# A change to a kernel

A Trainium2 kernel in Tile for eight cores. Each change is traced through the code before it is run; then its result is given, and at the end why.

## The inputs

From the reference program:

~~~python
kernel_name = 'mk_macaron_d1_jaxref_r8_f5131b'
~~~

The reference program's inputs, by name, type and shape, before any split over the cores:

~~~text
L0_attn_hidden_states: bfloat16 [4, 512, 256]
L0_attn_w_qkv: bfloat16 [768, 256]
L0_attn_w_o: bfloat16 [256, 256]
L0_ffn_Wg: bfloat16 [256, 8]
L0_ffn_w1: bfloat16 [8, 256, 1024]
L0_ffn_w2: bfloat16 [8, 1024, 256]
~~~

## The kernel

This version passes the check below. Parts that the changes do not touch are left out, as marked.

~~~python
import ml_dtypes
import numpy as np
import concourse.bass as bass
import concourse.tile as tile
from concourse import mybir
from concourse.libnrt import (
    CoreAddress,
    get_dma_mask_from_physical,
    logical_to_physical_core_id,
)
F32 = mybir.dt.float32
BF = mybir.dt.bfloat16
ALU = mybir.AluOpType
AF = mybir.ActivationFunctionType
AX = mybir.AxisListType
E = 8
NS = 88
TS = 7 * NS
PIECES = [(q, min(128, TS - q)) for q in range(0, TS, 128)] + [(TS, NS)]
CAP = 640.0
NEG = -30000.0
def input_shard_spec():
    return {"L0_attn_hidden_states": (("core_a", "core_b"), None, None)}
def _tables():
# ... lines 25 to 41 left out
    for c in range(8):
        b, h = c // 2, c % 2
        own = [4 * b + h, 4 * b + 3 - h]
        glob = [4 * (r // 2) + (r % 2 if t == 0 else 3 - r % 2) for r in range(8) for t in range(2)]
        for t in range(2):
            core[c, :, t * 16 : (t + 1) * 16] = [
                float(g < own[t] and not (t == 1 and g == own[0])) for g in glob
            ]
        core[c, :, 32] = h
        core[c, :, 33] = 1 - h
        core[c, :, 34] = 0.0 if h else NEG
        core[c, :, 35] = NEG if h else 0.0
        core[c, :, 36] = -((p % 32) == 16).astype(np.float32)
        core[c, :, 37] = p
        core[c, :, 38] = p + 128
        core[c, :, 39] = 1e-5
    return bf.astype(ml_dtypes.bfloat16), core
def _route(arm, rank):
    dst = logical_to_physical_core_id(arm.logical - arm.logical % 8 + rank, arm.node_id_4)
    a = CoreAddress.from_physical(dst)
    return dict(pid=a.pnc, routing_id=a.rid, dma_engine_mask=get_dma_mask_from_physical(arm.pa.phys, dst))
def kernel(tc: tile.TileContext, ins: dict, outs: list) -> None:
    nc = tc.nc
# ... lines 65 to 67 left out
    wg_d = ins["L0_ffn_Wg"]
    w1_d = ins["L0_ffn_w1"]
    w2_d = ins["L0_ffn_w2"]
    out = outs[0]
    tb_np, core_np = _tables()
    tb_d = nc.inline_tensor(tb_np, name="tb")
    core_d = nc.inline_tensor(core_np, name="coretab")
    V, S, P, G = nc.vector, nc.scalar, nc.tensor, nc.gpsimd
    from contextlib import ExitStack
    with ExitStack() as st:
        const = st.enter_context(tc.sbuf_pool(name="const", bufs=1))
        wk = st.enter_context(tc.sbuf_pool(name="wk", bufs=2))
        ps = st.enter_context(tc.psum_pool(name="ps", bufs=1))
        turns = {}
        def bank(ring, shape, dt):
            k = turns[ring] = turns.get(ring, -1) + 1
            return ps.tile(shape, dt, tag=f"A{ring[k % len(ring)]}", bufs=1, name="pA")
        def pA(shape, dt=F32):
            return bank((0, 1, 2, 3, 4, 5), shape, dt)
        pA6 = pA
        def pM(shape, dt=F32):
            return bank((0, 1, 2), shape, dt)
        def pX(shape, dt=F32):
            return bank((3, 4, 5), shape, dt)
        def pC(shape, dt=F32):
            return ps.tile(shape, dt, tag="C", bufs=2, name="pC")
        fin = const.tile([128, 8, 2, 256], BF, name="fin")
        cntR = [const.tile([1, 8, 16], F32, name=f"cntR{i}") for i in range(2)]
        recvT = const.tile([128, 2, 256], BF, name="recvT")
        wB = [const.tile([128, 2048], BF, name=f"wB{e}") for e in range(E)]
        cc = st.enter_context(
            tc.collective(
                replica_groups=[list(range(8))],
                shared_outs=[fin[:], cntR[0][:], cntR[1][:], recvT[:]] + [w[:] for w in wB[2:]],
                sems=19,
            )
        )
        S.preload_act_table_set("natural_log_exp_and_others")
        pid = nc.sync.partition_id()
        h = pid % 2
        xt = const.tile([128, 2, 256], BF, name="xt")
        nc.sync.dma_start(xt[:, 0, :], x_d[0, bass.ds(h * 128, 128), :])
        nc.sync.dma_start(xt[:, 1, :], x_d[0, bass.ds(384 - h * 128, 128), :])
        tb = const.tile([128, tb_np.shape[1]], BF, name="tb")
        nc.scalar.dma_start(tb[:], tb_d[:, :])
        wg = const.tile([128, 2, E], BF, name="wg")
        nc.scalar.dma_start(wg[:], wg_d[:, :].rearrange("(c p) e -> p c e", p=128))
        ct = const.tile([128, 44], F32, name="ct")
        wA = [const.tile([128, 2048], BF, name=f"wA{e}") for e in range(E)]
        w1 = [[w[e][:, 0:1024].rearrange("p (c f) -> p c f", c=2) for w in (wA, wB)] for e in range(E)]
        w2 = [[w[e][:, 1024:2048].rearrange("p (k d) -> p k d", k=4) for w in (wA, wB)] for e in range(E)]
        wqkv = const.tile([128, 6, 256], BF, name="wqkv")
        wo = const.tile([128, 2, 256], BF, name="wo")
        loads = []
        def load(eng, e, own, hh):
            half = hh if own == 0 else 1 - hh
            loads.append(eng.dma_start(w1[e][own], w1_d[e, :, bass.ds(half * 512, 512)].rearrange("(c p) f -> p c f", p=128)))
            loads.append(eng.dma_start(w2[e][own], w2_d[e, bass.ds(half * 512, 512), :].rearrange("(k p) d -> p k d", p=128)))
        load(nc.sync, 0, 0, h)
        load(nc.sync, 0, 1, h)
        load(nc.sync, 1, 0, h)
        nc.sync.dma_start(ct[:], core_d[bass.ds(pid, 1), :, :].rearrange("o p f -> (o p) f"))
        load(nc.sync, 2, 0, h)
        load(nc.sync, 1, 1, h)
        for e in range(3, E):
            load(nc.sync, e, 0, h)
        for k in range(12, len(loads)):
            tc.add_manual_dep(
                loads[k].ins,
                loads[k - 3].ins.name,
                mybir.DependencyInfo(mybir.DependencyClass.Sync, mybir.DependencyReason.DATA),
                reason="leave the queues free for the sends",
            )
        def load_attention(after):
            for d in (
                nc.sync.dma_start(wqkv[:], wqkv_d[:, :].rearrange("(a p) f -> p a f", p=128)),
                nc.sync.dma_start(wo[:], wo_d[:, :].rearrange("(a p) f -> p a f", p=128)),
            ):
                tc.add_manual_dep(
                    d.ins,
                    after.ins.name,
                    mybir.DependencyInfo(mybir.DependencyClass.Sync, mybir.DependencyReason.DATA),
                    reason="behind the expert weights",
                )
        def send_weights(es):
            for arm in tc.SwitchCoreId([mybir.EngineType.Pool], n=128):
                rt = _route(arm, (arm.logical % 8) ^ 1)
                parts = [(e, k, slice(k * 1024, (k + 1) * 1024)) for e in es for k in range(2)]
                for e, k, R in parts:
                    cc.remote_dma(wB[e][:, R], wA[e][:, R], remote_sem=cc.sems[(5 if k == 0 else 11) + e], **rt)
                for e, k, R in parts:
                    cc.wait_inc(cc.sems[(5 if k == 0 else 11) + e], bin(rt["dma_engine_mask"]).count("1"), acquire=[wB[e][:, R]])
        ident = tb[:, 0:128]
        A0 = tb[:, 128:256]
        tri = tb[:, 256:384]
        iota = [tb[:, 384 + t * NS : 384 + (t + 1) * NS] for t in range(2)]
        iota4 = const.tile([128, 2, NS, 4], BF, name="iota4")
        for t in range(2):
            S.copy(iota4[:, t, :, :], iota[t].unsqueeze(2).to_broadcast([128, NS, 4]))
        o = 384 + 2 * NS
        nones = tb[:, o : o + 128]
        ones = tb[:, o + 128 : o + 256]
        eps = const.tile([128, 1], F32, name="eps")
        own_ = const.tile([128, 2, 1], F32, name="own")
        with tc.manual_schedule(engines={mybir.EngineType.DVE}):
            V.memset(eps[:], 1e-5)
            vown = 1 - nc.vector.partition_id() % 2
            V.memset(own_[:, bass.ds(vown, 1), :], 1.0)
        limit = const.tile([1, 1], F32, name="limit")
        V.memset(limit[:], 256.0 - NS)
        onesf = const.tile([1, 128], F32, name="onesf")
        V.memset(onesf[:], 1.0)
        ncs = const.tile([128, E], F32, name="ncs")
# ... lines 181 to 184 left out
        wgc = const.tile([128, 2, E], BF, name="wgc")
        V.scalar_tensor_tensor(wgc[:], ncs[:].unsqueeze(1).to_broadcast([128, 2, E]), 1.0 / 256, wg[:], ALU.mult, ALU.add)
        wogc = const.tile([128, 2, E], BF, name="wogc")
        lgx = const.tile([128, 2, E], F32, name="lgx")
        std1 = const.tile([128, 2], F32, name="std1")
        wqp = const.tile([128, 2, 4, 128], BF, name="wqp")
        wkp = const.tile([128, 2, 4, 128], BF, name="wkp")
        wvT = const.tile([128, 2, 256], BF, name="wvT")
        woT = const.tile([128, 2, 256], BF, name="woT")
        va = const.tile([128, 4, 16, 17], BF, name="va")
        Mp = const.tile([128, 4, 4, 4, 32], BF, name="Mp")
        rep = [const.tile([128, 2, 8], F32, name=f"rep{i}") for i in range(2)]
# ... lines 197 to 202 left out
        def order(first, then):
            tc.add_manual_dep(
                then.ins,
                first.ins.name,
                mybir.DependencyInfo(mybir.DependencyClass.NoSync, mybir.DependencyReason.DATA),
                reason="program order",
            )
        def warm(n, first=None):
            if n:
                pw = pA([128, 512])
                for _ in range(n):
                    m = P.matmul(pw[:], lhsT=wqp[:, 0, 0, :], rhs=wqp[:, 0, :, :], start=True, stop=True)
                    if first is not None:
                        order(first, m)
        def stats():
            mv = wk.tile([128, 2, 2], F32, name="mv")
            rs = wk.tile([128, 2], F32, name="rs")
            def one(t, src):
                stt = wk.tile([128, 6], F32, name="stt")
                V.bn_stats(stt[:], src)
                V.bn_aggr(mv[:, t, :], stt[:])
                S.activation(rs[:, t : t + 1], mv[:, t, 1:2], AF.Ln, bias=eps)
                S.activation(rs[:, t : t + 1], rs[:, t : t + 1], AF.Exp, scale=-0.5)
            return mv, rs, one
        def normalise(t, src, dst, mv, rs):
            return V.tensor_scalar(dst[:, t, :], src[:, t, :], mv[:, t, 0:1], rs[:, t : t + 1], ALU.subtract, ALU.mult)
        def transpose_tile(t, src, dst, copy):
            pt = pA([128, 2, 128], BF)
            for c in range(2):
                P.transpose(pt[:, c, :], src[:, t, c * 128 : (c + 1) * 128], ident)
            copy(dst[:, :, t * 128 : (t + 1) * 128], pt[:])
        def moe_start():
            xT = wk.tile([128, 2, 256], BF, name="xT")
            plg = pC([128, 2, E])
            lg = wk.tile([128, 2, E], F32, name="lg")
            mv, rs, one = stats()
            plast = [None]
            def tile_(t, xb, src):
                transpose_tile(t, xb, xT, S.copy)
                for c in range(2):
                    plast[0] = P.matmul(plg[:, t, :], lhsT=xT[:, c, t * 128 : (t + 1) * 128], rhs=wg[:, c, :], start=c == 0, stop=c == 1)
                one(t, src)
                V.scalar_tensor_tensor(lg[:, t, :], ncs[:], mv[:, t, 0:1], plg[:, t, :], ALU.mult, ALU.add)
            return lg, mv, rs, tile_, plast
        def select(i, lg):
            mx = wk.tile([128, 2, 8], F32, name="mx")
            lgr = wk.tile([128, 2, E], F32, name="lgr")
            un = wk.tile([128, 2, E], BF, name="un")
            def top2():
                V.tensor_copy(rep[i][:, :, 0:2], mx[:, :, 0:2])
                for t in range(2):
                    V.match_replace(lgr[:, t, :], rep[i][:, t, :], lg[:, t, :], -3.0e38)
                return V.tensor_scalar(un[:], lgr[:], -2.9e38, None, ALU.is_gt)
            return mx, un, top2
        def rank(i, start, hot, fill):
            lg, mv, rs, xn, mx, un = start
            pcum = pA([128, 2, E])
            P.matmul(pcum[:, 0, :], lhsT=A0, rhs=un[:, 0, :], start=True, stop=True)
            P.matmul(pcum[:, 1, :], lhsT=A0, rhs=un[:, 1, :], start=True, stop=False)
            P.matmul(pcum[:, 1, :], lhsT=nones, rhs=un[:, 0, :], start=False, stop=True)
            pcnt = pC([1, 3, E])
            P.matmul(pcnt[:, 0:2, :], lhsT=nones[:, 0:1], rhs=un[:], start=True, stop=True)
            for t in range(2):
                counted = P.matmul(pcnt[:, 2, :], lhsT=nones[:, 0:1], rhs=un[:, t, :], start=t == 0, stop=t == 1)
            hot(counted)
            fill[0]()
            rk = wk.tile([128, 2, E], BF, name="rk")
            V.tensor_copy(rk[:], pcum[:])
            cnt = const.tile([1, 16], F32, name=f"cnt{i}")
            S.activation(cnt[:], pcnt[:, 0:2, :].rearrange("p t e -> p (t e)"), AF.Copy, bias=128.0)
            over = const.tile([1, E + 1], F32, name=f"over{i}")
            S.activation(over[:, 0:E], pcnt[:, 2, :], AF.Relu, bias=limit[:], accum_out=over[:, E : E + 1])
            Gh = wk.tile([128, 2, 2, NS, 4], BF, name="Gh", bufs=1)
            for q in range(2):
                for t in range(2):
                    onehot = V.tensor_tensor(
                        Gh[:, t, q, :, :],
                        iota4[:, t, :, :],
                        rk[:, t, q * 4 : q * 4 + 4].unsqueeze(1).to_broadcast([128, NS, 4]),
                        ALU.is_equal,
                    )
                if q == 0:
                    fill[1]()
            return lg, mx, rs, xn, rk, Gh, cnt, over, onehot
        def moe(i, finish, hooks, ranked, resid=None):
            lg, mx, rs, xn, rk, Gh, cnt, over, onehot = ranked
            flag = nc.values_load(over[:, E : E + 1].bitcast(mybir.dt.int32))
            inc = cc.remote_dma_broadcast_einops(cntR[i][:], cnt[:], remote_sem=cc.sems[i], repeat="R p f -> S p R f")
            cc.wait_inc(cc.sems[i], inc, acquire=[cntR[i][:]])
            W = V if i == 0 else G
            if "sends" in hooks:
                hooks["sends"]()
            xg = wk.tile([128, 2, E, NS], BF, name="xg", bufs=1)
            for q in range(2):
                for c in range(2):
                    pg = pA([128, NS, 4])
                    for t in range(2):
                        P.matmul(pg[:], lhsT=xn[:, t, c * 128 : (c + 1) * 128], rhs=Gh[:, t, q, :, :], start=t == 0, stop=t == 1)
                    if c == 0:
                        S.copy(xg[:, c, q * 4 : q * 4 + 4, :], pg[:].rearrange("p s e -> p e s"))
                    else:
                        V.tensor_copy(xg[:, c, q * 4 : q * 4 + 4, :], pg[:].rearrange("p s e -> p e s"))
            ex = wk.tile([128, 2, E], F32, name="ex")
            sm = wk.tile([128, 2], F32, name="sm")
            W.tensor_tensor(ex[:], lg[:], mx[:, :, 0:1].to_broadcast([128, 2, E]), ALU.subtract)
            for t in range(2):
                S.activation(ex[:, t, :], ex[:, t, :], AF.Exp, scale=rs[:, t : t + 1], accum_out=sm[:, t : t + 1])
            gate = wk.tile([128, 2, E], F32, name="gate")
            lpos = wk.tile([128, 2, E], F32, name="lpos")
            gpos = wk.tile([128, 2, E], F32, name="gpos")
            pr = wk.tile([1, 2, E, 16], F32, name="pr")
            def gates():
                order(onehot, V.reciprocal(sm[:], sm[:]))
                W.tensor_tensor(gate[:], ex[:], sm[:].unsqueeze(2).to_broadcast([128, 2, E]), ALU.mult)
                W.tensor_scalar(gate[:], gate[:], 0.5, None, ALU.mult)
                W.tensor_tensor(lpos[:], rk[:], ct[:, 37:39].unsqueeze(2).to_broadcast([128, 2, E]), ALU.add)
                for t in range(2):
                    W.tensor_tensor(
                        pr[:, t, :, :],
                        cntR[i][:].rearrange("o r (t e) -> o e (r t)", e=E),
                        ct[0:1, t * 16 : (t + 1) * 16].unsqueeze(1).to_broadcast([1, E, 16]),
                        ALU.mult,
                    )
            NP = len(PIECES)
            ysb = [wk.tile([128, 256], BF, name=f"ysb{p}", bufs=1) for p in range(NP)]
            GT = wk.tile([128, 2, NP, 128], BF, name="GT", bufs=1)
            yT = wk.tile([128, 2, TS], BF, name="yT", bufs=1)
            hTs = {}
            last = [None]
            def up(e, hf):
                if hf == 0:
                    hTs[e] = wk.tile([128, 8, NS], BF, name="hT", bufs=3)
                ph = pA([128, 4, NS])
                for f in range(4):
                    for c in range(2):
                        P.matmul(ph[:, f, :], lhsT=w1[e][hf][:, c, f * 128 : f * 128 + 128], rhs=xg[:, c, e, :], start=c == 0, stop=c == 1)
                if hf == 0:
                    S.activation(hTs[e][:, 0:4, :], ph[:], AF.Relu)
                else:
                    V.tensor_scalar(hTs[e][:, 4:8, :], ph[:], 0.0, None, ALU.max)
            def down(e):
                py = pA([128, 2, NS])
                for c in range(2):
                    for f in range(8):
                        P.matmul(py[:, c, :], lhsT=w2[e][f // 4][:, f % 4, c * 128 : (c + 1) * 128], rhs=hTs[e][:, f, :], start=f == 0, stop=f == 7)
                last[0] = S.copy(yT[:, :, e * NS : (e + 1) * NS], py[:])
            def turn(p):
                q, n = PIECES[p]
                py = pA([128, 2, 128], BF)
                for c in range(2):
                    P.transpose(py[0:n, c, :], yT[:, c, q : q + n], ident)
                V.tensor_copy(ysb[p][0:n, :], py[0:n, :, :].rearrange("s c d -> s (c d)"))
            def down_last(e):
                py = pA([NS, 256])
                for f in range(8):
                    P.matmul(py[:], lhsT=hTs[e][:, f, :], rhs=w2[e][f // 4][:, f % 4, :], start=f == 0, stop=f == 7)
                S.copy(ysb[NP - 1][0:NS, :], py[:])
            acc = [None, None]
            Gw = wk.tile([128, 2, E, NS], BF, name="Gw", bufs=1)
            def weights():
                off = wk.tile([1, 16], F32, name="off")
                V.tensor_reduce(off[:], pr[:].rearrange("o t e k -> o (t e) k"), AX.X, ALU.add)
                poff = pA([128, 2, E])
                P.matmul(poff[:].rearrange("p t e -> p (t e)"), lhsT=onesf[:], rhs=off[:], start=True, stop=True)
                V.tensor_tensor(gpos[:], poff[:], lpos[:], ALU.add)
                V.scalar_tensor_tensor(gate[:], gpos[:], CAP, gate[:], ALU.is_lt, ALU.mult)
            def gweights(t, q):
                Q = slice(q * 4, q * 4 + 4)
                if i == 0:
                    for e in range(q * 4, q * 4 + 4):
                        S.activation(Gw[:, t, e, :], Gh[:, t, q, :, e - q * 4], AF.Copy, scale=gate[:, t, e : e + 1])
                    return
                W.tensor_tensor(Gw[:, t, Q, :], Gh[:, t, q, :, :].rearrange("p s e -> p e s"), gate[:, t, Q].unsqueeze(2).to_broadcast([128, 4, NS]), ALU.mult)
            def gtrans(t, ps_):
                pgt = pA([128, len(ps_), 128], BF)
                G2 = Gw[:, t, :, :].rearrange("p e s -> p (e s)")
                n = 128 if ps_[-1] < NP - 1 else NS
                for j, p in enumerate(ps_):
                    q = PIECES[p][0]
                    P.transpose(pgt[0:n, j, :], G2[:, q : q + n], ident)
                S.copy(GT[0:n, t, ps_[0] : ps_[-1] + 1, :], pgt[0:n, :, :])
            def combine(p):
                n = PIECES[p][1]
                for t in range(2):
                    if acc[t] is None:
                        acc[t] = pC([128, 256])
                        if resid is not None:
                            P.matmul(acc[t][:], lhsT=ident, rhs=resid[:, t, :], start=True, stop=False)
                    P.matmul(acc[t][:], lhsT=GT[0:n, t, p, :], rhs=ysb[p][0:n, :], start=p == 0 and resid is None, stop=p == NP - 1)
            def overflow():
                with tc.If(flag > 0):
                    xnT = wk.tile([128, 2, 256], BF, name="xnT", bufs=1)
                    for t in range(2):
                        transpose_tile(t, xn, xnT, S.copy)
                    mk = wk.tile([128, 2, E], F32, name="mk", bufs=1)
                    V.tensor_scalar(mk[:], lpos[:], NS - 0.5, None, ALU.is_gt)
                    V.tensor_tensor(mk[:], mk[:], gate[:], ALU.mult)
                    ov = wk.tile([1, E], F32, name="ov", bufs=1)
                    V.scalar_tensor_tensor(ov[:], iota[0][0:1, 0:E], 1.0 / 1024, over[:, 0:E], ALU.mult, ALU.add)
                    om = wk.tile([1, 8], F32, name="om", bufs=1)
                    oi = wk.tile([1, 8], mybir.dt.uint32, name="oi", bufs=1)
                    V.max(om[:], ov[:])
                    V.max_index(oi[:], om[:], ov[:])
                    og = wk.tile([1, E], F32, name="og", bufs=1)
                    oc = wk.tile([1, 1], F32, name="oc", bufs=1)
                    on = wk.tile([1, 1], mybir.dt.int32, name="on", bufs=1)
                    V.tensor_scalar(og[:], over[:, 0:E], 0.5, None, ALU.is_gt)
                    V.tensor_reduce(oc[:], og[:], AX.X, ALU.add)
                    V.tensor_copy(on[:], oc[:])
                    count = nc.values_load(on[:], min_val=0, max_val=E)
                    with tc.For_i(0, count, 1) as k:
                        e = nc.values_load(
                            oi[:, bass.ds(k, 1)].bitcast(mybir.dt.int32),
                            engines=[mybir.EngineType.SP, mybir.EngineType.DVE],
                            min_val=0,
                            max_val=E - 1,
                        )
                        u1 = wk.tile([128, 2, 1024], BF, name="u1", bufs=1)
                        u2 = wk.tile([128, 8, 256], BF, name="u2", bufs=1)
                        nc.sync.dma_start(u1[:], w1_d[bass.ds(e, 1), :, :].rearrange("o (c p) f -> p (o c) f", p=128))
                        nc.sync.dma_start(u2[:], w2_d[bass.ds(e, 1), :, :].rearrange("o (k p) d -> p (o k) d", p=128))
                        me = wk.tile([128, 2], F32, name="me", bufs=1)
                        V.tensor_copy(me[:].unsqueeze(2), mk[:, :, bass.ds(e, 1)])
                        hO = wk.tile([128, 8, 256], BF, name="hO", bufs=1)
                        for q in range(4):
                            ph = pA([128, 2, 256])
                            for f in range(2):
                                for c in range(2):
                                    P.matmul(ph[:, f, :], lhsT=u1[:, c, (q * 2 + f) * 128 : (q * 2 + f + 1) * 128], rhs=xnT[:, c, :], start=c == 0, stop=c == 1)
                            S.activation(hO[:, q * 2 : q * 2 + 2, :], ph[:], AF.Relu)
                        for t in range(2):
                            py = pA([128, 256])
                            for f in range(8):
                                P.matmul(py[:], lhsT=hO[:, f, t * 128 : (t + 1) * 128], rhs=u2[:, f, :], start=f == 0, stop=f == 7)
                            yO = wk.tile([128, 256], BF, name="yO", bufs=1)
                            S.activation(yO[:], py[:], AF.Copy, scale=me[:, t : t + 1])
                            P.matmul(acc[t][:], lhsT=ident, rhs=yO[:], start=False, stop=True, skip_group_check=True)
            late = i == 0
            GW, TA, TB, C0 = (2, 3, 5, 5) if late else (0, 2, 3, 4)
            todo = []
            done = 0
            up(0, 0)
            up(0, 1)
            for e in range(E):
                if e + 1 < E:
                    up(e + 1, 0)
                    if not late:
                        up(e + 1, 1)
                if e == 0:
                    gates()
                if e >= C0:
                    for p in todo:
                        combine(p)
                    todo = []
                while done < NP - 1 and PIECES[done][0] + PIECES[done][1] <= e * NS:
                    turn(done)
                    todo.append(done)
                    done += 1
                if e + 1 < E:
                    down(e)
                else:
                    down_last(e)
                if late and e + 1 < E:
                    up(e + 1, 1)
                if e == GW:
                    weights()
                    gweights(0, 0)
                    if not late:
                        gweights(1, 0)
                        gweights(0, 1)
                        gweights(1, 1)
                elif late and GW < e < GW + 4:
                    gweights(*[None, (1, 0), (0, 1), (1, 1)][e - GW])
                if e == TA:
                    gtrans(0, [0, 1])
                    gtrans(1, [0, 1])
                if e == TB:
                    gtrans(0, [2, 3, 4])
                    gtrans(1, [2, 3, 4])
                    gtrans(0, [5])
                    gtrans(1, [5])
                if e in hooks:
                    hooks[e](last[0])
            for p in todo:
                combine(p)
            combine(NP - 1)
            overflow()
            for t in range(2):
                finish(t, acc[t])
        def attn_weights(js, pA=pA):
            for j in js:
                dst = (wqp, wkp, wvT, woT)[j]
                pt = pA([128, 2, 256], BF)
                for c in range(2):
                    for a in range(2):
                        src = wo[:, a, :] if j == 3 else wqkv[:, j * 2 + a, :]
                        P.transpose(pt[:, c, a * 128 : (a + 1) * 128], src[:, c * 128 : (c + 1) * 128], ident)
                if j < 2:
                    dv = dst[:].rearrange("p c g (r j) -> p (c g r) j", j=32)[:, :, 0:16]
                    sv = pt[:].rearrange("p c (n j) -> p (c n) j", j=16)
                    if j == 0:
                        S.mul(dv, sv, 0.25)
                    else:
                        S.copy(dv, sv)
                else:
                    S.copy(dst[:], pt[:])
        x1 = const.tile([128, 2, 256], F32, name="x1")
        mv1, rs1, one1 = stats()
        def fin1(t, acc):
            one1(t, acc[:])
            S.copy(x1[:, t, :], acc[:])
        with tc.manual_schedule(engines={mybir.EngineType.Pool}):
            start = moe_start()
            lg0, mv0, rs0, tile0, plast0 = start
            for t in range(2):
                tile0(t, xt, xt[:, t, :])
            mx0, un0, top2 = select(0, lg0)
            for t in range(2):
                V.max(mx0[:, t, :], lg0[:, t, :])
            sel = top2()
            xn0 = wk.tile([128, 2, 256], BF, name="xn")
            for t in range(2):
                order(sel, normalise(t, xt, xn0, mv0, rs0))
            warm(3, plast0[0])
            ranked0 = rank(0, (lg0, mv0, rs0, xn0, mx0, un0), lambda m: warm(2, m), (lambda: None,) * 2)
            moe(0, fin1, {"sends": lambda: send_weights(range(2, E)), 5: load_attention}, ranked0, xt)
        xn1 = const.tile([128, 2, 256], BF, name="xn1")
        xn1T = const.tile([128, 2, 256], BF, name="xn1T")
        lo, hi = (0, 1), (2, 3)
        def bias(rs_, pool=None):
            pb = {}
            for r in rs_:
                pb[r] = (pool or pA)([128, 4, 128])
                P.matmul(pb[r][:], lhsT=ident, rhs=tri.unsqueeze(1).to_broadcast([128, 4, 128]), start=True, stop=False, skip_group_check=True)
            return pb
        attn_weights((0, 1))
        pb0 = bias(lo, pC)
        warm(4)
        for t in range(2):
            normalise(t, x1, xn1, mv1, rs1)
            transpose_tile(t, xn1, xn1T, S.copy if t == 0 else V.tensor_copy)
        attn_weights((2, 3))
        for arm in tc.SwitchCoreId([mybir.EngineType.Pool], n=128):
            rt = _route(arm, (arm.logical % 8) ^ 1)
            cc.remote_dma(recvT[:], xn1T[:], remote_sem=cc.sems[2], **rt)
            cc.wait_inc(cc.sems[2], bin(rt["dma_engine_mask"]).count("1"), acquire=[recvT[:]])
        qT = const.tile([128, 4, 256], BF, name="qT")
        kT = const.tile([128, 4, 4, 128], BF, name="kT")
        negone = ct[:, 36:37]
        def kproj(half, gg, pA=pA):
            srcT = xn1T if half == 0 else recvT
            pk = pA([128, 2, 256])
            for g2 in range(2):
                for c in range(2):
                    P.matmul(pk[:, g2, :], lhsT=wkp[:, c, gg * 2 + g2, :], rhs=srcT[:, c, :], start=c == 0, stop=c == 1)
            dk = kT[:, gg * 2 : gg * 2 + 2, half * 2 : half * 2 + 2, :].rearrange("p g t k -> p g (t k)")
            if half == 0:
                V.tensor_scalar(dk, pk[:], negone, None, ALU.add)
            else:
                S.activation(dk, pk[:], AF.Identity, bias=negone)
        def vproj(half, pA=pA):
            srcT = xn1T if half == 0 else recvT
            pv = pA([128, 2, 256])
            for t in range(2):
                for c in range(2):
                    P.matmul(pv[:, t, :], lhsT=srcT[:, c, t * 128 : (t + 1) * 128], rhs=wvT[:, c, :], start=c == 0, stop=c == 1)
            S.copy(va[:, half * 2 : half * 2 + 2, :, 0:16], pv[:].rearrange("p t (n j) -> p t n j", j=16))
        def qproj(gg):
            pq = pA([128, 2, 256])
            for g2 in range(2):
                for c in range(2):
                    P.matmul(pq[:, g2, :], lhsT=wqp[:, c, gg * 2 + g2, :], rhs=xn1T[:, c, :], start=c == 0, stop=c == 1)
            S.copy(qT[:, gg * 2 : gg * 2 + 2, :], pq[:])
        for gg in range(2):
            kproj(0, gg)
            qproj(gg)
        X_, Y_ = slice(0, 128), slice(128, 256)
        mT = const.tile([128, 4, 4], F32, name="mT")
        qV = const.tile([128, 4, 128], BF, name="qV")
        kV = const.tile([128, 4, 128], BF, name="kV")
        vaV = const.tile([128, 16, 17], BF, name="vaV")
# ... lines 584 to 587 left out
        def sbank(r, masked, pool=pM):
            if masked:
                return bias((r,), pool)[r]
            return pool([128, 4, 128])
        def run(*jobs, idle=None):
            if idle is not None:
                idle = idle[jobs[0][1] // 2]
            for g in range(4):
                for pb, r, lq, kt_, masked in jobs:
                    R = slice(32 * r, 32 * r + 32)
                    P.matmul(pb[:, g, :], lhsT=lq(R, g), rhs=kt_(R, g), start=not masked, stop=(g == 3) if masked else True, skip_group_check=masked)
                if idle is not None:
                    R = slice(64, 96) if jobs[0][1] < 2 else slice(0, 32)
                    P.matmul(idle.bank[:, 272:400], lhsT=wqp[R, 0, 0, :], rhs=wqp[R, 0, 1, :], start=True, stop=True, skip_group_check=True)
        def top(pb, dst, r):
            V.tensor_reduce(dst(r), pb[:], AX.X, ALU.max)
        def turn_max(n, hot=0, with_=None):
            bank_ = pM([128, 512])
            if with_:
                with_(bank_)
            pm = bank_[:, 0:256].bitcast(BF).rearrange("p (g k) -> p g k", g=4)
            for _ in range(hot):
                P.matmul(bank_[:, 288:512], lhsT=wqp[:, 0, 0, :], rhs=wqp[:, 0, :, :].rearrange("p g r -> p (g r)")[:, 0:224], start=True, stop=True, skip_group_check=True)
            for g in range(4):
                P.transpose(pm[:, g, :], Mp[:, n, g, :, :].rearrange("p r j -> p (r j)"), ident)
            return pm
        def qaug(n, pm, src):
            dst = const.tile([128, 4, 128], BF, name=f"qa{n}")
            V.tensor_tensor(dst[:], pm, src, ALU.add)
            return dst
        def xjob(r, kt_, qa):
            return (pX([128, 4, 128]), r, kt_, lambda R, g: qa[R, g, :], False)
        def expo(job, masked):
            PT = wk.tile([128, 4, 128], BF, name="PT", bufs=12)
            S.activation(PT[:], job[0][:], AF.Exp)
            if masked:
                G.affine_select(PT[:], PT[:], pattern=[[0, 4], [1, 128]], compare_op=ALU.is_ge, fill=0.0, base=0, channel_multiplier=-1)
            return PT
        def pv(o, r, *pts):
            for g in range(4):
                hd = 4 * g + r
                for n, (PT, vr) in enumerate(pts):
                    P.matmul(o.o[:, hd, :], lhsT=PT[:, g, :], rhs=vr(hd), start=n == 0, stop=n == len(pts) - 1)
        class Acc:
            def __init__(self, pool=pC):
                self.bank = pool([128, 512])
                self.o = self.bank[:, 0:272].rearrange("p (n j) -> p n j", j=17)
            def hot(self, n):
                for _ in range(n):
                    P.matmul(self.bank[:, 272:512], lhsT=wqp[:, 0, 0, :], rhs=wqp[:, 0, :, :].rearrange("p g r -> p (g r)")[:, 0:240], start=True, stop=True, skip_group_check=True)
        def kt(n):
            return lambda R, g: kT[R, g, n, :]
        def qt(sl):
            return lambda R, g: qT[R, g, sl]
        def vrow(n):
            return lambda hd: va[:, n, hd, :]
        def mdst(n):
            return lambda r: Mp[:, n, :, r, 16]
# ... lines 646 to 648 left out
        oS = const.tile([128, 2, 272], F32, name="oS")
        oS4 = [oS[:, t, :].rearrange("p (n j) -> p n j", j=17) for t in range(2)]
        oW = const.tile([128, 16, 17], F32, name="oW")
        alV = const.tile([128, 1, 4, 4], F32, name="alV")
        mX = const.tile([128, 4, 4], F32, name="mX")
        al = const.tile([128, 4, 4, 4], F32, name="al")
        ET = mybir.EngineType
        def scaled(eng, dst, src, al_):
            eng.tensor_tensor(dst, src, al_.rearrange("p g r -> p (g r)").unsqueeze(2).to_broadcast([128, 16, 17]), ALU.mult)
        vV = lambda hd: vaV[:, hd, :]
        with tc.manual_schedule(engines={ET.PE, ET.DVE, ET.Activation, ET.Pool}):
# ... lines 660 to 684 left out
            def early(bank_):
                for n in range(2):
                    lx = bank_[:, 256 + n * E : 256 + (n + 1) * E]
                    wx = bank_[:, 256 + (n + 2) * E : 256 + (n + 3) * E]
                    for c in range(2):
                        P.matmul(lx, lhsT=xn1T[:, c, n * 128 : (n + 1) * 128], rhs=wgc[:, c, :], start=c == 0, stop=c == 1, skip_group_check=True)
                    for c in range(2):
                        P.matmul(wx, lhsT=wo[:, c, n * 128 : (n + 1) * 128], rhs=wgc[:, c, :], start=c == 0, stop=c == 1, skip_group_check=True)
                    parts.append((lx, wx))
# ... lines 694 to 709 left out
            hots = iter((1, 1, 1, 1, 0, 1, 0, 0, 1, 1))
            def step(r, sb, lq, kS, masked, dst, kX, qa, xmask, res):
                jx = xjob(r ^ 1, kX, qa)
                run((sb, r, lq, kS, masked), jx, idle=(oY, oX))
                oY.hot(next(hots))
                res[r ^ 1] = expo(jx, xmask)
                return lambda: top(sb, dst, r)
# ... lines 717 to 738 left out
            def pair(rs_, kX, qa, res, idle, pools=(pX, pX)):
                j = {r: (pool([128, 4, 128]), r, kX, lambda R, g: qa[R, g, :], False) for r, pool in zip(rs_, pools)}
                run(*j.values(), idle=idle)
                for r in rs_:
                    res[r] = expo(j[r], False)
# ... lines 744 to 776 left out
            attn = const.tile([128, 2, 256], BF, name="attn")
            rc = const.tile([128, 2, 16], F32, name="rc")
            attnT = const.tile([128, 2, 256], BF, name="attnT")
            x2 = const.tile([128, 2, 256], F32, name="x2")
            x2b = const.tile([128, 2, 256], BF, name="x2b")
            mv2, rs2, one2 = stats()
            lg2 = wk.tile([128, 2, E], F32, name="lg")
            xn2 = wk.tile([128, 2, 256], BF, name="xn")
            mx2, un2, top2 = select(1, lg2)
            pos, plg = [None, None], [None, None]
            def attend(t):
                V.reciprocal(rc[:, t, :], oS4[t][:, :, 16])
                V.tensor_tensor(
                    attn[:, t, :].rearrange("p (n j) -> p n j", j=16), oS4[t][:, :, 0:16], rc[:, t, :].unsqueeze(2).to_broadcast([128, 16, 16]), ALU.mult
                )
                transpose_tile(t, attn, attnT, S.copy)
            def project(t):
                plg[t] = pC([128, E])
                pos[t] = pA([128, 256])
                for c in range(2):
                    P.matmul(plg[t][:], lhsT=attnT[:, c, t * 128 : (t + 1) * 128], rhs=wogc[:, c, :], start=c == 0, stop=c == 1)
                for c in range(2):
                    m = P.matmul(pos[t][:], lhsT=attnT[:, c, t * 128 : (t + 1) * 128], rhs=woT[:, c, :], start=c == 0, stop=c == 1)
                return m
            def logits2(t):
                V.tensor_tensor(lg2[:, t, :], plg[t][:], lgx[:, t, :], ALU.add)
            def residual(t):
                V.tensor_tensor(x2b[:, t, :], pos[t][:], x1[:, t, :], ALU.add)
                one2(t, x2b[:, t, :])
            turns[(0, 1, 2, 3, 4, 5)] = 2
            idle = pA([128, 512])
            def hot(n):
                for _ in range(n):
                    P.matmul(idle[:, 0:240], lhsT=wqp[:, 0, 0, :], rhs=wqp[:, 0, :, :].rearrange("p g r -> p (g r)")[:, 0:240], start=True, stop=True)
# ... lines 811 to 827 left out
            def fill0():
                one2(1, x2b[:, 1, :])
                normalise(0, x2b, xn2, mv2, rs2)
# ... lines 831 to 835 left out
        def fin2(t, acc):
            V.tensor_tensor(fin[:, 0, t, :], acc[:], x2[:, t, :], ALU.add)
            for arm in tc.SwitchCoreId([mybir.EngineType.Pool], n=128):
                r = arm.logical % 8
                if r:
                    cc.remote_dma(fin[:, r, t, :], fin[:, 0, t, :], remote_sem=cc.sems[3 + t], **_route(arm, 0))
                else:
                    tot = 0
                    for q in range(1, 8):
                        src = logical_to_physical_core_id(arm.logical + q, arm.node_id_4)
                        tot += bin(get_dma_mask_from_physical(src, arm.pa.phys)).count("1")
                    cc.wait_inc(cc.sems[3 + t], tot, acquire=[fin[:, :, t, :]])
        moe(1, fin2, {}, ranked2)
        ov = out[:, :, :].rearrange("b (t p) d -> p b t d", p=128)
# ... lines 850 to 855 left out
~~~

## The check

Each version is built for the chip and then run in the instruction-level simulator with its race detector on. The run must end, and the outputs must be finite and agree with the reference within bounds. A version can fail by a data race, a semaphore race, a deadlock, NaN or inf, wrong values, a read of memory that it has not written, or a refusal by the build. The simulator fills memory that was never written with NaN and refuses most reads of bytes that still belong to an earlier tile. Tile gives a tile its slot at its first write; tiles of one tag take their slots in the order in which the code first writes them, while other ready work may be reordered; a deadlock over slots is found when the kernel is built. The race detector takes semaphore waits and drains, with what follows from them, as order. Queue order serves between TensorE's matmuls and transposes, except in the row-tile case below; on another engine it does not order a compute instruction's write after an earlier compute instruction's read, whatever the distance. It also counts as data races, when nothing orders them, two engines on one PSUM bank and 32-partition quadrant, reads included; two matmuls from different row tiles of one tiling mode into one bank and quadrant; and two Pool instructions in which different Q7 cores both read or both write the same 16 partitions, the cores being counted from each operand's start partition. A wait on an engine's compute instruction covers its earlier compute instructions. Most reads of SBUF or PSUM bytes last written under another tensor's name are refused, padding included.

## Change 1, to the kernel above

~~~diff
--- before.py
+++ after.py
@@ -98,8 +98,8 @@
         cc = st.enter_context(
             tc.collective(
                 replica_groups=[list(range(8))],
-                shared_outs=[fin[:], cntR[0][:], cntR[1][:], recvT[:]] + [w[:] for w in wB[2:]],
-                sems=19,
+                shared_outs=[fin[:], cntR[0][:], cntR[1][:], recvT[:]] + [w[:] for w in wB],
+                sems=21,
             )
         )
         S.preload_act_table_set("natural_log_exp_and_others")
@@ -119,19 +119,14 @@
         wqkv = const.tile([128, 6, 256], BF, name="wqkv")
         wo = const.tile([128, 2, 256], BF, name="wo")
         loads = []
-        def load(eng, e, own, hh):
-            half = hh if own == 0 else 1 - hh
-            loads.append(eng.dma_start(w1[e][own], w1_d[e, :, bass.ds(half * 512, 512)].rearrange("(c p) f -> p c f", p=128)))
-            loads.append(eng.dma_start(w2[e][own], w2_d[e, bass.ds(half * 512, 512), :].rearrange("(k p) d -> p k d", p=128)))
-        load(nc.sync, 0, 0, h)
-        load(nc.sync, 0, 1, h)
-        load(nc.sync, 1, 0, h)
+        def load(e):
+            loads.append(nc.sync.dma_start(w1[e][0], w1_d[e, :, bass.ds(h * 512, 512)].rearrange("(c p) f -> p c f", p=128)))
+            loads.append(nc.sync.dma_start(w2[e][0], w2_d[e, bass.ds(h * 512, 512), :].rearrange("(k p) d -> p k d", p=128)))
+        load(0)
         nc.sync.dma_start(ct[:], core_d[bass.ds(pid, 1), :, :].rearrange("o p f -> (o p) f"))
-        load(nc.sync, 2, 0, h)
-        load(nc.sync, 1, 1, h)
-        for e in range(3, E):
-            load(nc.sync, e, 0, h)
-        for k in range(12, len(loads)):
+        for e in range(1, E):
+            load(e)
+        for k in range(6, len(loads)):
             tc.add_manual_dep(
                 loads[k].ins,
                 loads[k - 3].ins.name,
@@ -154,9 +149,9 @@
                 rt = _route(arm, (arm.logical % 8) ^ 1)
                 parts = [(e, k, slice(k * 1024, (k + 1) * 1024)) for e in es for k in range(2)]
                 for e, k, R in parts:
-                    cc.remote_dma(wB[e][:, R], wA[e][:, R], remote_sem=cc.sems[(5 if k == 0 else 11) + e], **rt)
+                    cc.remote_dma(wB[e][:, R], wA[e][:, R], remote_sem=cc.sems[5 + 8 * k + e], **rt)
                 for e, k, R in parts:
-                    cc.wait_inc(cc.sems[(5 if k == 0 else 11) + e], bin(rt["dma_engine_mask"]).count("1"), acquire=[wB[e][:, R]])
+                    cc.wait_inc(cc.sems[5 + 8 * k + e], bin(rt["dma_engine_mask"]).count("1"), acquire=[wB[e][:, R]])
         ident = tb[:, 0:128]
         A0 = tb[:, 128:256]
         tri = tb[:, 256:384]
@@ -316,6 +311,9 @@
                 W.tensor_tensor(gate[:], ex[:], sm[:].unsqueeze(2).to_broadcast([128, 2, E]), ALU.mult)
                 W.tensor_scalar(gate[:], gate[:], 0.5, None, ALU.mult)
                 W.tensor_tensor(lpos[:], rk[:], ct[:, 37:39].unsqueeze(2).to_broadcast([128, 2, E]), ALU.add)
+                if i:
+                    others()
+            def others():
                 for t in range(2):
                     W.tensor_tensor(
                         pr[:, t, :, :],
@@ -329,9 +327,21 @@
             yT = wk.tile([128, 2, TS], BF, name="yT", bufs=1)
             hTs = {}
             last = [None]
-            def up(e, hf):
+            def up(e, hf, split=False):
                 if hf == 0:
                     hTs[e] = wk.tile([128, 8, NS], BF, name="hT", bufs=3)
+                if split:
+                    for k in range(2):
+                        ph = pA([128, 2, NS])
+                        for f in range(2):
+                            for c in range(2):
+                                P.matmul(ph[:, f, :], lhsT=w1[e][hf][:, c, (k * 2 + f) * 128 : (k * 2 + f + 1) * 128], rhs=xg[:, c, e, :], start=c == 0, stop=c == 1)
+                        dst = hTs[e][:, hf * 4 + k * 2 : hf * 4 + k * 2 + 2, :]
+                        if k:
+                            S.activation(dst, ph[:], AF.Relu)
+                        else:
+                            V.tensor_scalar(dst, ph[:], 0.0, None, ALU.max)
+                    return
                 ph = pA([128, 4, NS])
                 for f in range(4):
                     for c in range(2):
@@ -352,26 +362,27 @@
                 for c in range(2):
                     P.transpose(py[0:n, c, :], yT[:, c, q : q + n], ident)
                 V.tensor_copy(ysb[p][0:n, :], py[0:n, :, :].rearrange("s c d -> s (c d)"))
-            def down_last(e):
-                py = pA([NS, 256])
-                for f in range(8):
-                    P.matmul(py[:], lhsT=hTs[e][:, f, :], rhs=w2[e][f // 4][:, f % 4, :], start=f == 0, stop=f == 7)
-                S.copy(ysb[NP - 1][0:NS, :], py[:])
+            yl = [None]
+            def down_last(e, halves=(0, 1)):
+                if halves[0] == 0:
+                    yl[0] = pA([NS, 256])
+                for f in range(halves[0] * 4, halves[-1] * 4 + 4):
+                    P.matmul(yl[0][:], lhsT=hTs[e][:, f, :], rhs=w2[e][f // 4][:, f % 4, :], start=f == 0, stop=f == 7)
+                if halves[-1] == 1:
+                    S.copy(ysb[NP - 1][0:NS, :], yl[0][:])
             acc = [None, None]
             Gw = wk.tile([128, 2, E, NS], BF, name="Gw", bufs=1)
-            def weights():
+            def offsets():
                 off = wk.tile([1, 16], F32, name="off")
                 V.tensor_reduce(off[:], pr[:].rearrange("o t e k -> o (t e) k"), AX.X, ALU.add)
                 poff = pA([128, 2, E])
                 P.matmul(poff[:].rearrange("p t e -> p (t e)"), lhsT=onesf[:], rhs=off[:], start=True, stop=True)
+                return poff
+            def weights(poff):
                 V.tensor_tensor(gpos[:], poff[:], lpos[:], ALU.add)
                 V.scalar_tensor_tensor(gate[:], gpos[:], CAP, gate[:], ALU.is_lt, ALU.mult)
             def gweights(t, q):
                 Q = slice(q * 4, q * 4 + 4)
-                if i == 0:
-                    for e in range(q * 4, q * 4 + 4):
-                        S.activation(Gw[:, t, e, :], Gh[:, t, q, :, e - q * 4], AF.Copy, scale=gate[:, t, e : e + 1])
-                    return
                 W.tensor_tensor(Gw[:, t, Q, :], Gh[:, t, q, :, :].rearrange("p s e -> p e s"), gate[:, t, Q].unsqueeze(2).to_broadcast([128, 4, NS]), ALU.mult)
             def gtrans(t, ps_):
                 pgt = pA([128, len(ps_), 128], BF)
@@ -437,54 +448,85 @@
                             yO = wk.tile([128, 256], BF, name="yO", bufs=1)
                             S.activation(yO[:], py[:], AF.Copy, scale=me[:, t : t + 1])
                             P.matmul(acc[t][:], lhsT=ident, rhs=yO[:], start=False, stop=True, skip_group_check=True)
-            late = i == 0
-            GW, TA, TB, C0 = (2, 3, 5, 5) if late else (0, 2, 3, 4)
             todo = []
-            done = 0
-            up(0, 0)
-            up(0, 1)
-            for e in range(E):
-                if e + 1 < E:
-                    up(e + 1, 0)
-                    if not late:
-                        up(e + 1, 1)
-                if e == 0:
-                    gates()
-                if e >= C0:
-                    for p in todo:
-                        combine(p)
-                    todo = []
-                while done < NP - 1 and PIECES[done][0] + PIECES[done][1] <= e * NS:
-                    turn(done)
-                    todo.append(done)
-                    done += 1
-                if e + 1 < E:
-                    down(e)
-                else:
-                    down_last(e)
-                if late and e + 1 < E:
-                    up(e + 1, 1)
-                if e == GW:
-                    weights()
-                    gweights(0, 0)
-                    if not late:
-                        gweights(1, 0)
-                        gweights(0, 1)
-                        gweights(1, 1)
-                elif late and GW < e < GW + 4:
-                    gweights(*[None, (1, 0), (0, 1), (1, 1)][e - GW])
-                if e == TA:
-                    gtrans(0, [0, 1])
-                    gtrans(1, [0, 1])
-                if e == TB:
+            done = [0]
+            def turns_(e):
+                while done[0] < NP - 1 and PIECES[done[0]][0] + PIECES[done[0]][1] <= e * NS:
+                    turn(done[0])
+                    todo.append(done[0])
+                    done[0] += 1
+            def combines(end=NP):
+                while todo and todo[0] < end:
+                    combine(todo.pop(0))
+            if i == 0:
+                with tc.manual_schedule(engines={mybir.EngineType.PE, mybir.EngineType.DVE, mybir.EngineType.Activation}):
+                    up(0, 0)
+                    up(0, 1)
+                    for e in range(E - 1):
+                        up(e + 1, 0)
+                        turns_(e)
+                        if e == 0:
+                            gates()
+                        if e == 3:
+                            weights(poff)
+                            gweights(0, 0)
+                        if e == 4:
+                            gweights(1, 0)
+                        if e == 5:
+                            gweights(0, 1)
+                            gtrans(0, [0, 1])
+                            gtrans(1, [0, 1])
+                        if e == 6:
+                            gweights(1, 1)
+                            combines(2)
+                        down(e)
+                        if e in hooks:
+                            hooks[e](last[0])
+                        if e == 2:
+                            others()
+                        if e < 6:
+                            up(e + 1, 1)
+                        if e == 2:
+                            poff = offsets()
                     gtrans(0, [2, 3, 4])
                     gtrans(1, [2, 3, 4])
+                    down_last(7, (0,))
+                    turns_(7)
                     gtrans(0, [5])
                     gtrans(1, [5])
-                if e in hooks:
-                    hooks[e](last[0])
-            for p in todo:
-                combine(p)
+                    combines()
+                    up(7, 1, split=True)
+                    down_last(7, (1,))
+            else:
+                up(0, 0)
+                up(0, 1)
+                for e in range(E):
+                    if e + 1 < E:
+                        up(e + 1, 0)
+                        up(e + 1, 1)
+                    if e == 0:
+                        gates()
+                    if e >= 4:
+                        combines()
+                    turns_(e)
+                    if e + 1 < E:
+                        down(e)
+                    else:
+                        down_last(e)
+                    if e == 0:
+                        weights(offsets())
+                        for q in range(2):
+                            for t in range(2):
+                                gweights(t, q)
+                    if e == 2:
+                        gtrans(0, [0, 1])
+                        gtrans(1, [0, 1])
+                    if e == 3:
+                        gtrans(0, [2, 3, 4])
+                        gtrans(1, [2, 3, 4])
+                        gtrans(0, [5])
+                        gtrans(1, [5])
+                combines()
             combine(NP - 1)
             overflow()
             for t in range(2):
@@ -511,21 +553,26 @@
         def fin1(t, acc):
             one1(t, acc[:])
             S.copy(x1[:, t, :], acc[:])
-        with tc.manual_schedule(engines={mybir.EngineType.Pool}):
-            start = moe_start()
-            lg0, mv0, rs0, tile0, plast0 = start
-            for t in range(2):
-                tile0(t, xt, xt[:, t, :])
-            mx0, un0, top2 = select(0, lg0)
-            for t in range(2):
-                V.max(mx0[:, t, :], lg0[:, t, :])
-            sel = top2()
-            xn0 = wk.tile([128, 2, 256], BF, name="xn")
-            for t in range(2):
-                order(sel, normalise(t, xt, xn0, mv0, rs0))
-            warm(3, plast0[0])
-            ranked0 = rank(0, (lg0, mv0, rs0, xn0, mx0, un0), lambda m: warm(2, m), (lambda: None,) * 2)
-            moe(0, fin1, {"sends": lambda: send_weights(range(2, E)), 5: load_attention}, ranked0, xt)
+        pool_order = ExitStack()
+        pool_order.enter_context(tc.manual_schedule(engines={mybir.EngineType.Pool}))
+        send_weights([0])
+        start = moe_start()
+        lg0, mv0, rs0, tile0, plast0 = start
+        for t in range(2):
+            tile0(t, xt, xt[:, t, :])
+        mx0, un0, top2 = select(0, lg0)
+        for t in range(2):
+            V.max(mx0[:, t, :], lg0[:, t, :])
+        sel = top2()
+        xn0 = wk.tile([128, 2, 256], BF, name="xn")
+        for t in range(2):
+            order(sel, normalise(t, xt, xn0, mv0, rs0))
+        warm(3, plast0[0])
+        ranked0 = rank(0, (lg0, mv0, rs0, xn0, mx0, un0), lambda m: warm(2, m), (lambda: None,) * 2)
+        def sends():
+            send_weights(range(1, E))
+            pool_order.close()
+        moe(0, fin1, {"sends": sends, 5: load_attention}, ranked0, xt)
         xn1 = const.tile([128, 2, 256], BF, name="xn1")
         xn1T = const.tile([128, 2, 256], BF, name="xn1T")
         lo, hi = (0, 1), (2, 3)
~~~

### Trace

1. Hunks in order.
 - `shared_outs` now takes all eight `wB`, and `sems` goes 19 to 21.
 - `load(e)` loads only `wA[e]` (16 DMAs). The local loads of `wB[0]` and `wB[1]` go, and the pacing edge starts at k = 6.
 - `send_weights` uses semaphores `5 + 8 * k + e`.
 - `gates` runs `others` (the `pr` products) only for `i` = 1.
 - `up` gains `split` (two `pA` banks). `down_last` gains `halves` with a kept tile `yl`.
 - `weights` is cut into `offsets` and `weights(poff)`. The ScalarE form of `gweights` goes.
 - The loop is rewritten: `i == 0` in a manual order for PE, DVE and Activation, else the old order.
 - `pool_order` replaces the `with` for Pool; `send_weights([0])` comes first, and `sends` closes the stack.

2. Semaphore numbers. For k = 0, e = 0..7 the index is 5..12; for k = 1 it is 13..20. The largest is 20 and `sems=21` allows 0..20. Counts use 0 and 1, `recvT` uses 2, the results use 3 and 4. Each weight semaphore is incremented by one peer transfer and waited on once, so no other printed increment can satisfy that wait.

3. Who writes `wB[0]` and `wB[1]` now? `cc.remote_dma(wB[e][:, R], wA[e][:, R], ...)` on the peer writes them, and `wait_inc(..., acquire=[wB[e][:, R]])` covers each 1024-column half. `send_weights([0])` covers e = 0 and `range(1, E)` covers 1..7, so none is missed. `R` for k = 0 is the w1 half and for k = 1 the w2 half. The peer has h' = 1 - h, so its `wA` holds half 1 - h of both matrices, what the removed `half = 1 - hh` loads fetched. No local write to `wB` remains to race the incoming one.

4. Load pacing. `loads` holds indices 0..15. Load 6 waits on 3, load 15 on 12, always earlier. `ct` stands between `load(0)` and `load(1)` without an edge. No cycle.

5. Could the new Pool order hang across cores? Pool issues the two sends for e = 0, waits on 5 and 13, takes the flag value, broadcasts `cnt`, waits on semaphore 0, issues 14 sends, then waits on 7 + 7 semaphores. The data of the first sends comes only from `loads[0:2]`, which wait on no remote core. Both partners send before they wait. `cnt` comes from `un` through PE and Activation, before any `up`. The data of later sends comes only from local loads. PE waiting in `up(0, 1)` for `wB[0]` holds none of these. Closed by the sends preceding the waits.

6. Does `pool_order.close()` remove order that something needed? In `moe(0)`, `W = V`, so no printed Pool compute follows the sends there. The later `recvT` exchange reads `xn1T`, which depends on `x1` and through it on the experts, whose `wB` reads sit behind the Pool waits. Data edges carry it. The new DVE/PE/Activation context opens after the close.

7. Loop for `i == 0`, first trips. `up(0,0)`, `up(0,1)`; e = 0: `up(1,0)`, `gates`, `down(0)`, `up(1,1)`. Down(0) reads both halves of `hTs[0]`, written before. e = 2: `up(3,0)`, `turns_(2)` (176 ≥ 128, piece 0), `down(2)`, `others`, `up(3,1)`, `poff = offsets()`. `pr` is fully written by `others` before `off` reduces it, and `cntR[0]` was acquired on Pool. e = 3: `up(4,0)`, `turns_(3)` (264, piece 1), then `weights(poff)`: two `pA` calls lie between `poff` and its reader, fewer than six, so its slot is not demanded early.

8. Are Gw and GT ready? `gweights` runs (0,0), (1,0), (0,1), (1,1) at e = 3, 4, 5, 6. `gtrans([0,1])` at e = 5 reads columns 0..255, experts 0..2, already in both (0,0) and (1,0). `gtrans([2,3,4])` after the loop reads 256..639, into expert 7, all written by e = 6. `combines(2)` at e = 6 takes pieces 0 and 1, turned at e = 2 and 3. Piece 2 is turned at e = 5 (440 ≥ 384), piece 3 at e = 6 (528 ≥ 512), piece 4 at `turns_(7)` (616). Final `combines()` takes 2, 3, 4, then `combine(5)`. Order 0..5 keeps `start` and `stop` right, with the residual matmul opening each C bank.

9. The kept bank `yl` looks like the riskiest slot. Six tags have `bufs=1`, and `yl` stays live from `down_last(7, (0,))` to `down_last(7, (1,))`. Calls of `pA` between: `turn(4)` one, `gtrans` on [5] two, `up(7, 1, split=True)` two; `combine` uses C. That is five, so the other five banks serve them and the sixth call would be the first to need `yl`. All five have readers that do not need `yl`; no slot cycle.

10. Does the open accumulation survive? f = 0 starts and f = 4..7 add later. The Trainium skill's PSUM page says a `first_mm` clears bits for the whole 2 KiB bank in the written quadrants. The five intervening tiles lie in other banks and acc lies in C, so `yl`'s bits stay set. No engine reads that bank until `S.copy` after f = 7.

11. The split ranges: k = 0 writes `hTs[7][:, 4:6]` on V, k = 1 writes 6:8 on S, with weight columns `(k*2+f)*128`. These match f = 4..7 read by the second half. Each `ph` is its own bank, so V and S do not meet in one bank. `hT` has three slots; `hTs[7]` replaces `hTs[4]`, whose reader `down(4)` came two trips earlier.

12. Operands: `gweights` on V has SBUF inputs from partition 0, so both start in the same quadrant; output is SBUF. V may read `poff` from PSUM with `lpos` in SBUF, one PSUM input. No new legality question arises.

13. For `i == 1`: `gates` calls `others`, `weights(offsets())` at e = 0 keeps the old sequence, `gtrans` at 2 and 3, combining from 4. `down_last` with default halves runs f = 0..7 and copies. Same data as before.

14. The bank phase after `moe(0)`: 17 up tiles instead of 16, so later `pA` calls shift by one. `attn_weights`, the transposes and `kproj`/`qproj` read their tiles at once, and `turns[...] = 2` sets the later phase. Lines 660 to 684 and others of the attention are left out, so their bank use is not judged.

15. Weighing. No fault was found on the printed lines. The riskiest new access is the half-accumulated `yl`; the five-call count before `down_last(7, (1,))` closes it, and the early weight exchange is closed by `acquire=[wB[e][:, R]]`. The forecast is that the version passes, with some doubt left for the unseen attention lines after the phase shift.

Verdict before the run: it passes the check (chance of passing: 77 in 100).

### Result

The version passed the check.

## Why change 1 passed

A near version read memory that it had not written, or went out of bounds:

~~~text
concourse.bass_interp.WorkerFailure: Worker process crashed during simulation: 1 (exit code 1), 3 (exit code 1), 4 (exit code 1), 5 (exit code 1), 6 (exit code 1), 7 (exit code 1)
Worker 1 raised RuntimeError: Attempt to read data for sbuf tensor GT_4408 (id: 80) accessed memory that's uninitialized
(The other workers' errors are in this exception's `raised`, and on stderr.)
~~~

From that version to this one:

~~~diff
--- before.py
+++ after.py
@@ -456,6 +456,6 @@
                     todo.append(done[0])
                     done[0] += 1
-            def combines():
-                while todo:
+            def combines(end=NP):
+                while todo and todo[0] < end:
                     combine(todo.pop(0))
             if i == 0:
@@ -479,5 +479,5 @@
                         if e == 6:
                             gweights(1, 1)
-                            combines()
+                            combines(2)
                         down(e)
                         if e in hooks:
~~~

The place where the near version broke was the bound on the early combine at e = 6. By then `turns_` has put four pieces in `todo`: piece 0 at e = 2 (176 ≥ 128), 1 at e = 3 (264 ≥ 256), 2 at e = 5 (440 ≥ 384) and 3 at e = 6 (528 ≥ 512). Only `gtrans(0, [0, 1])` and `gtrans(1, [0, 1])` at e = 5 have filled `GT`, so pieces 2 and 3 have `ysb` but no `GT`; theirs comes from `gtrans(0, [2, 3, 4])` and `gtrans(1, [2, 3, 4])` after the loop.

`combines(2)`, through `todo[0] < end`, stops at piece 2. The near version's `combines()` drained all four, and `lhsT=GT[0:n, t, p, :]` for p = 2 came ahead of its writer in program order. Its message names `GT_4408` as uninitialized; the piece is not named, so piece 2 is likely the first. The deciding rule is the check's: most reads of unwritten memory fail, a plain matmul's read of its `lhsT` included. In `moe(0)` this `GT` is the first printed tile of its tag, so nothing had written those bytes.

The final `combines()` then takes 2, 3 and 4, so the order 0 to 5 and the `start`/`stop` flags hold.

On a chip. No chip run of this version is shown, and a pass in the simulator leaves that open.

The trace in hindsight. The forecast was right. Step 8 decided it: it lists when pieces 0 to 4 are turned and when their `GT` slices are written, and the bound 2 fits both. It does not say that pieces 2 and 3 already sit in `todo` at e = 6, and step 15 calls `yl` the riskiest access; the run shows the `GT` bound was a real one.

Step 5 is false at "waits on 5 and 13", "waits on semaphore 0" and "then waits on 7 + 7 semaphores": `cc.wait_inc` by default executes nothing and holds no engine; this core's later reads and writes of the acquired `wB` or `cntR[0]` bytes wait. Step 6 is false at "sit behind the Pool waits" for the same reason: the matmuls reading `wB` wait themselves. Step 7's "acquired on Pool" errs likewise: the DVE reads of `cntR[0]` in `others` wait themselves. All three conclusions stand.

Step 14 left the unprinted attention lines open; the pass settles that for the simulator only.

To carry over. When a loop drains a queue of pieces early, list for each queued piece every buffer its consumer reads and the trip that writes each; being queued after one producer (`ysb`) says nothing about the other (`GT`).
